# A change to a kernel

A Trainium2 kernel in Tile for eight cores. Each change is traced through the code before it is run; then its result is given, and at the end why.

## The inputs

From the reference program:

~~~python
kernel_name = 'mk_seq_postln_d1_jaxref_r4_790da4'
~~~

The reference program's inputs, by name, type and shape, before any split over the cores:

~~~text
L0_attn_x: bfloat16 [2, 2048, 256]
L0_attn_norm_w: bfloat16 [256]
L0_attn_norm_b: bfloat16 [256]
L0_attn_in_proj_w: bfloat16 [1024, 256]
L0_attn_conv_w: bfloat16 [512, 1, 4]
L0_attn_conv_b: bfloat16 [512]
L0_attn_x_proj_w: bfloat16 [33, 512]
L0_attn_dt_w: bfloat16 [512, 1]
L0_attn_dt_b: bfloat16 [512]
L0_attn_A_log: bfloat16 [512, 16]
L0_attn_D_skip: bfloat16 [512]
L0_attn_out_proj_w: bfloat16 [256, 512]
L0_ffn_router_w: bfloat16 [256, 8]
L0_ffn_router_b: bfloat16 [8]
L0_ffn_w1: bfloat16 [8, 256, 1024]
L0_ffn_b1: bfloat16 [8, 1024]
L0_ffn_w2: bfloat16 [8, 1024, 256]
L0_ffn_b2: bfloat16 [8, 256]
~~~

## The kernel

This version passes the check below. Lines that stand in the diff are not repeated here, as marked.

~~~python
import numpy as np
import ml_dtypes
from concourse import mybir
import concourse.bass as bass
F = mybir.dt.float32
B = mybir.dt.bfloat16
A = mybir.ActivationFunctionType
O = mybir.AluOpType
ALL = [list(range(8))]
NP = 4
T = 128
CAP = 640
NE = 8
def input_shard_spec():
    return {}
def _consts():
# ... lines 17 to 28 stand in the diff
    ones = np.ones((128, 128), np.float32)
    c = np.concatenate([ident, 2 * ident, tri, ones, sel.reshape(128, -1), red.reshape(128, -1), ind.reshape(128, -1)], 1)
    return c.astype(ml_dtypes.bfloat16)
def _percore():
    t = np.zeros((8, 128, 160), np.float32)
    for r in range(8):
        t[r, :, 0] = 1.0 if r > 0 else 0.0
        for q in range(r):
            t[r, q, 32:160] = 1.0
    return t.astype(ml_dtypes.bfloat16)
def kernel(tc, ins, outs):
    nc = tc.nc
    v, s, g, pe = nc.vector, nc.scalar, nc.gpsimd, nc.tensor
    I = {k[3:] if k.startswith("L0_") else k: a[tuple(slice(None) for _ in a.shape)] for k, a in ins.items()}
    pid = nc.sync.partition_id()
    cdram = nc.inline_tensor(_consts(), name="ctab")
    pdram = nc.inline_tensor(_percore(), name="ptab")
    from contextlib import ExitStack
    with ExitStack() as st:
# ... lines 48 to 175 stand in the diff
        for k in range(2):
# ... lines 177 to 386 stand in the diff
~~~

## The check

Each version is built for the chip and then run in the instruction-level simulator with its race detector on. The run must end, and the outputs must be finite and agree with the reference within bounds. A version can fail by a data race, a semaphore race, a deadlock, NaN or inf, wrong values, a read of memory that it has not written, or a refusal by the build. The simulator fills memory that was never written with NaN and refuses most reads of bytes that still belong to an earlier tile. Tile gives a tile its slot at its first write; tiles of one tag take their slots in the order in which the code first writes them, while other ready work may be reordered; a deadlock over slots is found when the kernel is built.

## Change 1, to the kernel above

~~~diff
--- before.py
+++ after.py
@@ -17,12 +17,11 @@
     ident = np.eye(128, dtype=np.float32)
     tri = np.triu(np.ones((128, 128), np.float32))
     sel = np.zeros((128, 8, 128), np.float32)
-    red = np.zeros((128, 8, 2, 128), np.float32)
+    red = np.zeros((128, 8, 192), np.float32)
     for i in range(8):
         for dd in range(8):
             sel[8 * i + dd, i, dd * 16:dd * 16 + 16] = 1
-            for h in range(2):
-                red[dd * 16:dd * 16 + 16, i, h, h * 64 + 8 * i + dd] = 1
+            red[dd * 16:dd * 16 + 16, i, 64 + 8 * i + dd] = 1
     ind = np.zeros((128, 4, 128), np.float32)
     for q in range(4):
         ind[q, q, :] = 1
@@ -48,128 +47,135 @@
         cp = st.enter_context(tc.sbuf_pool(name="const", bufs=1))
         wk = st.enter_context(tc.sbuf_pool(name="work", bufs=2))
         sc = st.enter_context(tc.sbuf_pool(name="scan", bufs=3))
-        prp_ = st.enter_context(tc.sbuf_pool(name="prep", bufs=1))
+        pc3 = st.enter_context(tc.sbuf_pool(name="piece", bufs=3))
+        tp = st.enter_context(tc.sbuf_pool(name="tmp", bufs=1))
         ps_gen = st.enter_context(tc.psum_pool(name="psg", bufs=2))
         ps_rep = st.enter_context(tc.psum_pool(name="psr", bufs=1))
         ps_y = st.enter_context(tc.psum_pool(name="psy", bufs=1))
         ps_h = st.enter_context(tc.psum_pool(name="psh", bufs=2))
         ps_o = st.enter_context(tc.psum_pool(name="pso", bufs=1))
-        xf = I["attn_x"].flatten_outer_dims()
-        xv = xf.rearrange("(p r t) d -> p r t d", p=NP, r=8)
-        x_sb = cp.tile([128, NP, 256], B, name="x_sb")
-        nc.sync.dma_start(x_sb[:, 0, :], xv[0, bass.ds(pid, 1), :, :].rearrange("o t d -> t (o d)"))
-        xh_sb = cp.tile([NP * 3, 256], B, name="xh_sb")
-        prev = (pid + 7) % 8
-        for p in range(NP):
-            if p % 2 == 0:
-                nc.sync.dma_start(xh_sb[3 * p:3 * p + 3, :], xv[p, bass.ds(prev, 1), 125:128, :].rearrange("o t d -> (o t) d"))
-            else:
-                nc.sync.dma_start(xh_sb[3 * p:3 * p + 3, :], xf[bass.ds(pid * 128 + (p * 1024 - 3), 3), :])
-        ct = cp.tile([128, 4 * 128 + 1024 + 2048 + 512], B, name="ct")
-        nc.sync.dma_start(ct[:, :512], cdram[:, :512])
-        ident = ct[:, 0:128]
-        ident2 = ct[:, 128:256]
-        tri = ct[:, 256:384]
-        ones = ct[:, 384:512]
-        sel = ct[:, 512:1536].rearrange("p (i c) -> p i c", i=8)
-        red = ct[:, 1536:3584].rearrange("p (i h c) -> p i h c", i=8, h=2)
-        ind = ct[:, 3584:4096].rearrange("p (q c) -> p q c", q=4)
-        pt = cp.tile([128, 160], B, name="pt")
-        nc.sync.dma_start(pt[:], pdram[bass.ds(pid, 1), :, :].rearrange("o p c -> p (o c)"))
-        pmask = pt[:, 0:1]
-        ltsel = pt[:8, 32:160]
-        wi_n = prp_.tile([128, 8, 256], B, name="wi_n", tag="vv")
-        nc.scalar.dma_start(wi_n[:], I["attn_in_proj_w"].rearrange("(a p) d -> p a d", p=128))
-        nc.sync.dma_start(x_sb[:, 1:, :], xv[1:, bass.ds(pid, 1), :, :].rearrange("p o t d -> t (p o) d"))
-        xw_n = cp.tile([33, 512], B, name="xw_n")
-        nc.scalar.dma_start(xw_n[:], I["attn_x_proj_w"])
-        wo_n = prp_.tile([128, 2, 512], B, name="wo_n", tag="ex")
-        nc.scalar.dma_start(wo_n[:], I["attn_out_proj_w"].rearrange("(b p) c -> p b c", p=128))
-        rows = cp.tile([32, 128], B, name="rows")
-        nc.scalar.dma_start(rows[0:2, :], I["attn_norm_w"].rearrange("(k p) -> k p", p=128))
-        nc.scalar.dma_start(rows[2:4, :], I["attn_norm_b"].rearrange("(k p) -> k p", p=128))
-        nc.scalar.dma_start(rows[4:8, :], I["attn_conv_b"].rearrange("(k p) -> k p", p=128))
-        nc.scalar.dma_start(rows[8:12, :], I["attn_dt_w"].rearrange("(k p) o -> k (p o)", p=128))
-        nc.scalar.dma_start(rows[12:16, :], I["attn_dt_b"].rearrange("(k p) -> k p", p=128))
-        nc.scalar.dma_start(rows[16:20, :], I["attn_D_skip"].rearrange("(k p) -> k p", p=128))
-        al = I["attn_A_log"].rearrange("(a s b d) n -> a s b (d n)", a=4, s=8, b=2)
-        for a in range(4):
-            nc.sync.dma_start(rows[20 + 2 * a:22 + 2 * a, :], al[a, bass.ds(pid, 1), :, :].rearrange("o b f -> (o b) f"))
-        cw_b = cp.tile([128, 4, 4], B, name="cw_b")
-        nc.scalar.dma_start(cw_b[:], I["attn_conv_w"].rearrange("(a p) o k -> p a (o k)", p=128))
-        nc.sync.dma_start(ct[:, 512:], cdram[:, 512:])
-        rw = cp.tile([128, 2, NE], B, name="rw")
-        nc.scalar.dma_start(rw[:], I["ffn_router_w"].rearrange("(k p) e -> p k e", p=128))
-        rb = cp.tile([1, NE], B, name="rb")
-        nc.scalar.dma_start(rb[:], I["ffn_router_b"].rearrange("(o e) -> o e", o=1))
-        bb = cp.tile([64, 2048], B, name="bb")
-        b1 = bb[0:4, :].rearrange("q (e h m) -> q e h m", e=NE, h=2)
-        b2 = bb[32:33, :].rearrange("q (e d) -> q e d", e=NE)
-        nc.scalar.dma_start(b1, I["ffn_b1"].rearrange("e (h q m) -> q e h m", h=2, q=4))
-        nc.scalar.dma_start(b2, I["ffn_b2"].rearrange("(o e) d -> o e d", o=1))
-        w1 = cp.tile([128, NE, 2, 1024], B, name="w1")
-        w2 = cp.tile([128, NE, 8, 256], B, name="w2")
-        for e in range(NE):
-            nc.sync.dma_start(w1[:, e], I["ffn_w1"][e].rearrange("(k p) h -> p k h", p=128))
-            nc.sync.dma_start(w2[:, e], I["ffn_w2"][e].rearrange("(q p) d -> p q d", p=128))
-        eps = cp.tile([128, 1], F, name="eps")
-        v.memset(eps[:], 1e-5)
-        def tr_ps(shape):
-            return ps_gen.tile(shape, B, name="g")
-        pr = tr_ps([128, 32])
-        pe.transpose(pr[:, :28], rows[:28, :], ident[:28, :28])
-        vecs = cp.tile([128, 28], F, name="vecs")
-        v.tensor_copy(vecs[:], pr[:, :28])
-        nw, nb, cb = vecs[:, 0:2], vecs[:, 2:4], vecs[:, 4:8]
-        dtw, dtb, dsk = vecs[:, 8:12], vecs[:, 12:16], vecs[:, 16:20]
-        An = cp.tile([128, 8], F, name="An")
-        s.activation(An[:], vecs[:, 20:28], A.Exp)
+        with tc.manual_schedule(engines={mybir.EngineType.Activation}):
+            _body(tc, nc, I, outs, pid, cdram, pdram, cp, wk, sc, pc3, tp, ps_gen, ps_rep, ps_y, ps_h, ps_o)
+def _body(tc, nc, I, outs, pid, cdram, pdram, cp, wk, sc, pc3, tp, ps_gen, ps_rep, ps_y, ps_h, ps_o):
+    v, s, g, pe = nc.vector, nc.scalar, nc.gpsimd, nc.tensor
+    def setE():
+        s.preload_act_table_set("natural_log_exp_and_others")
+    def setG():
+        s.preload_act_table_set("gelu_and_others")
+    setE()
+    xf = I["attn_x"].flatten_outer_dims()
+    xv = xf.rearrange("(p r t) d -> p r t d", p=NP, r=8)
+    ct = cp.tile([128, 4 * 128 + 1024 + 1536 + 512], B, name="ct")
+    ident, ident2, tri, ones = (ct[:, k * 128:(k + 1) * 128] for k in range(4))
+    sel = ct[:, 512:1536].rearrange("p (i c) -> p i c", i=8)
+    red = ct[:, 1536:3072].rearrange("p (i c) -> p i c", i=8)
+    ind = ct[:, 3072:3584].rearrange("p (q c) -> p q c", q=4)
+    x_sb = cp.tile([128, NP, 256], B, name="x_sb")
+    xh_sb = cp.tile([NP * 3, 256], B, name="xh_sb")
+    vb = cp.tile([128, 16], B, name="vb")
+    cw_b = cp.tile([128, 4, 4], B, name="cw_b")
+    cbr = cp.tile([1, 512], B, name="cbr")
+    dtr = cp.tile([1, 2, 512], B, name="dtr")
+    al_b = cp.tile([128, 4, 2], B, name="al_b")
+    pt = cp.tile([128, 160], B, name="pt")
+    wi_n = wk.tile([128, 8, 256], B, name="wi_n", tag="oa", bufs=1)
+    xw_n = tp.tile([33, 512], B, name="xw_n", tag="dl")
+    wo_n = tp.tile([128, 2, 512], B, name="wo_n", tag="ex")
+    nc.scalar.dma_start(wi_n[:], I["attn_in_proj_w"].rearrange("(a p) d -> p a d", p=128))
+    nc.sync.dma_start(x_sb[:, 0, :], xv[0, bass.ds(pid, 1), :, :].rearrange("o t d -> t (o d)"))
+    nc.scalar.dma_start(ct[:, :512], cdram[:, :512])
+    nc.scalar.dma_start(vb[:, 0:2], I["attn_norm_w"].rearrange("(k p) -> p k", p=128))
+    nc.scalar.dma_start(vb[:, 2:4], I["attn_norm_b"].rearrange("(k p) -> p k", p=128))
+    nc.scalar.dma_start(cw_b[:], I["attn_conv_w"].rearrange("(a p) o k -> p a (o k)", p=128))
+    prev = (pid + 7) % 8
+    nc.sync.dma_start(xh_sb[0:3, :], xv[0, bass.ds(prev, 1), 125:128, :].rearrange("o t d -> (o t) d"))
+    for p in range(1, NP):
+        nc.sync.dma_start(xh_sb[3 * p:3 * p + 3, :], xf[bass.ds(pid * 128 + (p * 1024 - 3), 3), :])
+    nc.sync.dma_start(x_sb[:, 1:, :], xv[1:, bass.ds(pid, 1), :, :].rearrange("p o t d -> t (p o) d"))
+    nc.sync.dma_start(pt[:], pdram[bass.ds(pid, 1), :, :].rearrange("o p c -> p (o c)"))
+    nc.scalar.dma_start(cbr[:], I["attn_conv_b"].rearrange("(o c) -> o c", o=1))
+    nc.scalar.dma_start(xw_n[:], I["attn_x_proj_w"])
+    g.dma_start(dtr[:, 0, :], I["attn_dt_w"].rearrange("c o -> o c"))
+    g.dma_start(dtr[:, 1, :], I["attn_dt_b"].rearrange("(o c) -> o c", o=1))
+    g.dma_start(vb[:, 4:8], I["attn_D_skip"].rearrange("(k p) -> p k", p=128))
+    al = I["attn_A_log"].rearrange("(a s b d) n -> s (d n) a b", a=4, s=8, b=2)
+    nc.sync.dma_start(al_b[:], al[bass.ds(pid, 1)].rearrange("o p a b -> p (o a) b"))
+    nc.sync.dma_start(ct[:, 512:], cdram[:, 512:])
+    g.dma_start(wo_n[:], I["attn_out_proj_w"].rearrange("(b p) c -> p b c", p=128))
+    rw = cp.tile([128, 2, NE], B, name="rw")
+    g.dma_start(rw[:], I["ffn_router_w"].rearrange("(k p) e -> p k e", p=128))
+    rb = cp.tile([1, NE], B, name="rb")
+    g.dma_start(rb[:], I["ffn_router_b"].rearrange("(o e) -> o e", o=1))
+    bb = cp.tile([64, 2048], B, name="bb")
+    b1 = bb[0:4, :].rearrange("q (e h m) -> q e h m", e=NE, h=2)
+    b2 = bb[32:33, :].rearrange("q (e d) -> q e d", e=NE)
+    g.dma_start(b1, I["ffn_b1"].rearrange("e (h q m) -> q e h m", h=2, q=4))
+    g.dma_start(b2, I["ffn_b2"].rearrange("(o e) d -> o e d", o=1))
+    w1 = cp.tile([128, NE, 2, 1024], B, name="w1")
+    w2 = cp.tile([128, NE, 8, 256], B, name="w2")
+    pmask = pt[:, 0:1]
+    ltsel = pt[:8, 32:160]
+    def load_weights(e):
+        nc.sync.dma_start(w1[:, e], I["ffn_w1"][e].rearrange("(k p) h -> p k h", p=128))
+        nc.sync.dma_start(w2[:, e], I["ffn_w2"][e].rearrange("(q p) d -> p q d", p=128))
+    eps = cp.tile([128, 1], F, name="eps")
+    v.memset(eps[:], 1e-5)
+    def tr_ps(shape):
+        return ps_gen.tile(shape, B, name="g")
+    def layer_stats(dst, src, P):
+        st6 = wk.tile([P, 6], F, name="st6")
+        v.bn_stats(st6[:], src)
+        v.bn_aggr(dst, st6[:])
+    mv = cp.tile([128, NP + 1, 2], F, name="mv")
+    rs = cp.tile([128, NP + 1], F, name="rs")
+    v.memset(mv[:], 1.0)
+    layer_stats(mv[:, 0, :], x_sb[:, 0, :], 128)
+    layer_stats(mv[:NP * 3, NP, :], xh_sb[:], NP * 3)
+    s.activation(rs[:, 0:1], mv[:, 0, 1:2], A.Ln, bias=eps[:])
+    s.activation(rs[:, 0:1], rs[:, 0:1], A.Exp, scale=-0.5)
+    for p in range(1, NP):
+        layer_stats(mv[:, p, :], x_sb[:, p, :], 128)
+    s.activation(rs[:, 1:], mv[:, 1:, 1], A.Ln, bias=eps[:])
+    s.activation(rs[:, 1:], rs[:, 1:], A.Exp, scale=-0.5)
+    vf = cp.tile([128, 4], F, name="vf")
+    v.tensor_copy(vf[:], vb[:, 0:4])
+    nw, nb = vf[:, 0:2], vf[:, 2:4]
+    wiT = cp.tile([128, 2, 1024], B, name="wiT")
+    for hh in range(2):
+        for k in range(2):
+            pw = tr_ps([128, 4, 128])
+            for a in range(4):
+                pe.transpose(pw[:, a, :], wi_n[:, hh * 4 + a, k * 128:(k + 1) * 128], ident)
+            v.tensor_scalar(wiT[:, k, hh * 512:(hh + 1) * 512], pw[:].rearrange("p a c -> p (a c)"), 1.0 if hh == 0 else 0.5, None, O.mult)
+    v.tensor_scalar(cw_b[:], cw_b[:], 0.5, None, O.mult)
+    diag = cp.tile([128, 16, 128], B, name="diag")
+    v.tensor_tensor(diag[:], ident[:, None, :].broadcast_to([128, 16, 128]),
+                    cw_b[:].rearrange("p a k -> p (a k)")[:, :, None].broadcast_to([128, 16, 128]), O.mult)
+    v.tensor_scalar(cbr[:], cbr[:], 0.5, None, O.mult)
+    xwT = cp.tile([128, 4, 33], B, name="xwT")
+    px = tr_ps([128, 4, 64])
+    for a in range(4):
+        pe.transpose(px[:, a, :33], xw_n[:, a * 128:(a + 1) * 128], ident[:33, :33])
+    v.tensor_copy(xwT[:], px[:, :, :33])
+    wx = cp.tile([128, 4, 2, 128], B, name="wx")
+    for q in range(2):
+        for a in range(4):
+            g.tensor_copy(wx[:, a, q, :].rearrange("p (d n) -> p d n", d=8),
+                          xwT[:, a, None, 1 + 16 * q:17 + 16 * q].broadcast_to([128, 8, 16]))
+    An = cp.tile([128, 8], F, name="An")
+    woT = cp.tile([128, 4, 256], B, name="woT")
+    def late_prep():
+        s.activation(An[:], al_b[:].rearrange("p a b -> p (a b)"), A.Exp)
         v.tensor_scalar(An[:], An[:], -1.0, None, O.mult)
-        cwf = cp.tile([128, 4, 4], F, name="cwf")
-        v.tensor_copy(cwf[:], cw_b[:])
-        wiT = cp.tile([128, 2, 1024], B, name="wiT")
-        for k in range(2):
-            for hh in range(2):
-                pw = tr_ps([128, 4, 128])
-                for a in range(4):
-                    pe.transpose(pw[:, a, :], wi_n[:, hh * 4 + a, k * 128:(k + 1) * 128], ident)
-                v.tensor_copy(wiT[:, k, hh * 512:(hh + 1) * 512], pw[:].rearrange("p a c -> p (a c)"))
-        diag = cp.tile([128, 4, 4, 128], B, name="diag")
-        for a in range(4):
-            for k in range(4):
-                v.tensor_scalar(diag[:, a, k, :], ident, cwf[:, a, k:k + 1], None, O.mult)
-        xwT = cp.tile([128, 4, 33], B, name="xwT")
-        px = tr_ps([128, 4, 64])
-        for a in range(4):
-            pe.transpose(px[:, a, :33], xw_n[:, a * 128:(a + 1) * 128], ident[:33, :33])
-        v.tensor_copy(xwT[:], px[:, :, :33])
-        wx = cp.tile([128, 4, 3, 128], B, name="wx")
-        for a in range(4):
-            v.tensor_copy(wx[:, a, 0, :].rearrange("p (d n) -> p d n", d=8), xwT[:, a, None, 1:17].broadcast_to([128, 8, 16]))
-            v.tensor_copy(wx[:, a, 1, :].rearrange("p (d n) -> p d n", d=8), xwT[:, a, None, 17:33].broadcast_to([128, 8, 16]))
-            v.tensor_copy(wx[:, a, 2, :], xwT[:, a, 0:1].broadcast_to([128, 128]))
-        woT = cp.tile([128, 4, 256], B, name="woT")
         for b in range(2):
             pw = tr_ps([128, 4, 128])
             for a in range(4):
                 pe.transpose(pw[:, a, :], wo_n[:, b, a * 128:(a + 1) * 128], ident)
             v.tensor_copy(woT[:, :, b * 128:(b + 1) * 128], pw[:])
-        def rstd_of(mv_var, n, name):
-            P = mv_var.shape[0]
-            r = wk.tile([P, n], F, name=name)
-            s.activation(r[:], mv_var, A.Ln, bias=eps[:P])
-            s.activation(r[:], r[:], A.Exp, scale=-0.5)
-            return r
-        def layer_stats(dst, src, P):
-            st6 = wk.tile([P, 6], F, name="st6")
-            v.bn_stats(st6[:], src)
-            v.bn_aggr(dst, st6[:])
-        mvh = cp.tile([NP * 3, 2], F, name="mvh")
-        layer_stats(mvh[:], xh_sb[:], NP * 3)
-        rsh = rstd_of(mvh[:, 1:2], 1, "rsh")
-        xnh = cp.tile([NP * 3, 256], B, name="xnh")
-        v.tensor_scalar(xnh[:], xh_sb[:], mvh[:, 0:1], rsh[:], O.subtract, O.mult)
-        hT = cp.tile([128, 2, NP * 3], B, name="hT")
+    xnh = cp.tile([NP * 3, 256], B, name="xnh")
+    hT = cp.tile([128, 2, NP * 3], B, name="hT")
+    def halo():
+        v.tensor_scalar(xnh[:], xh_sb[:], mv[:NP * 3, NP, 0:1], rs[:NP * 3, NP:NP + 1], O.subtract, O.mult)
         ph = tr_ps([128, 2, 16])
         for k in range(2):
             pe.transpose(ph[:, k, :NP * 3], xnh[:, k * 128:(k + 1) * 128], ident[:NP * 3, :NP * 3])
@@ -177,210 +183,268 @@
             v.tensor_scalar(hT[:, k, :], ph[:, k, :NP * 3], nw[:, k:k + 1], nb[:, k:k + 1], O.mult, O.add)
         for p in (0, 2):
             v.tensor_tensor(hT[:, :, 3 * p:3 * p + 3], hT[:, :, 3 * p:3 * p + 3], pmask[:, :, None].broadcast_to([128, 2, 3]), O.mult)
-        PIECE = {}
-        def pre(pl):
-            n = len(pl)
-            p0 = pl[0]
-            N = n * 128
-            mv = cp.tile([128, n, 2], F, name=f"mv{p0}")
-            for j, p in enumerate(pl):
-                layer_stats(mv[:, j, :], x_sb[:, p, :], 128)
-            rs = rstd_of(mv[:, :, 1], n, f"rs{p0}")
-            xn = prp_.tile([128, n, 256], B, name="xn")
-            xT = prp_.tile([128, 2, n, 131], B, name="xT")
-            for j, p in enumerate(pl):
-                v.tensor_scalar(xn[:, j, :], x_sb[:, p, :], mv[:, j, 0:1], rs[:, j:j + 1], O.subtract, O.mult)
-                pw = tr_ps([128, 2, 128])
+    PIECE = [dict() for _ in range(NP)]
+    def preA(p):
+        d = PIECE[p]
+        xn = tp.tile([128, 256], B, name="xn")
+        v.tensor_scalar(xn[:], x_sb[:, p, :], mv[:, p, 0:1], rs[:, p:p + 1], O.subtract, O.mult)
+        pw = tr_ps([128, 2, 128])
+        for k in range(2):
+            pe.transpose(pw[:, k, :], xn[:, k * 128:(k + 1) * 128], ident)
+        xT = tp.tile([128, 2, 131], B, name="xT")
+        for k in range(2):
+            s.activation(xT[:, k, 3:131], pw[:, k, :], A.Identity, bias=nb[:, k:k + 1], scale=nw[:, k:k + 1])
+        v.tensor_copy(xT[:, :, 0:3], hT[:, :, 3 * p:3 * p + 3])
+        xi = tp.tile([128, 4, 131], B, name="xi")
+        for a2 in range(2):
+            pi = ps_gen.tile([128, 2, 131], F, name="g")
+            for b in range(2):
+                a = 2 * a2 + b
                 for k in range(2):
-                    pe.transpose(pw[:, k, :], xn[:, j, k * 128:(k + 1) * 128], ident)
-                for k in range(2):
-                    s.activation(xT[:, k, j, 3:131], pw[:, k, :], A.Identity, bias=nb[:, k:k + 1], scale=nw[:, k:k + 1])
+                    pe.matmul(pi[:, b], wiT[:, k, a * 128:(a + 1) * 128], xT[:, k], start=(b == 0 and k == 0), stop=(b == 1 and k == 1))
+            s.activation(xi[:, 2 * a2:2 * a2 + 2], pi[:], A.Copy)
+        pcv = ps_gen.tile([128, 4, 128], F, name="g")
+        for a in range(4):
+            pe.matmul(pcv[:, a], cbr[:, a * 128:(a + 1) * 128], ones[0:1, :], start=a == 0, stop=False)
+            for k in range(4):
+                pe.matmul(pcv[:, a], diag[:, 4 * a + k, :], xi[:, a, k:k + 128], start=False, stop=(a == 3 and k == 3))
+        th = tp.tile([128, 4, 128], B, name="th")
+        s.activation(th[:], pcv[:], A.Tanh)
+        xc = tp.tile([128, 4, 128], B, name="xc")
+        v.scalar_tensor_tensor(xc[:], th[:], 1.0, pcv[:], O.add, O.mult)
+        pz = ps_gen.tile([128, 4, 128], F, name="g")
+        for a in range(4):
             for k in range(2):
-                v.tensor_copy(xT[:, k, :, 0:3], hT[:, k, 3 * p0:3 * (p0 + n)].rearrange("p (n c) -> p n c", n=n))
-            xi = prp_.tile([128, 4, n, 131], B, name="xi")
-            sz = cp.tile([128, 4, n, 128], B, name=f"sz{p0}")
-            xc = cp.tile([128, 4, n, 128], B, name=f"xc{p0}")
+                pe.matmul(pz[:, a], wiT[:, k, 512 + a * 128:512 + (a + 1) * 128], xT[:, k, 3:131], start=(a == 0 and k == 0), stop=(a == 3 and k == 1))
+        thz = tp.tile([128, 4, 128], B, name="thz")
+        s.activation(thz[:], pz[:], A.Tanh)
+        sz = pc3.tile([128, 4, 128], B, name="sz")
+        v.scalar_tensor_tensor(sz[:], thz[:], 1.0, pz[:], O.add, O.mult)
+        px0 = ps_gen.tile([1, 128], F, name="g")
+        for a in range(4):
+            pe.matmul(px0[:], xwT[:, a, 0:1], xc[:, a], start=a == 0, stop=a == 3)
+        xr = tp.tile([1, 128], B, name="xr")
+        v.tensor_copy(xr[:], px0[:])
+        bc = tp.tile([128, 2, 128], B, name="bc")
+        pb = ps_gen.tile([128, 2, 128], F, name="g")
+        for w in range(2):
             for a in range(4):
-                pi = ps_gen.tile([128, n, 131], F, name="g")
-                for k in range(2):
-                    pe.matmul(pi[:], wiT[:, k, a * 128:(a + 1) * 128], xT[:, k], start=k == 0, stop=k == 1)
-                v.tensor_copy(xi[:, a], pi[:])
-                pc = ps_gen.tile([128, n, 128], F, name="g")
-                for k in range(4):
-                    pe.matmul(pc[:], diag[:, a, k, :], xi[:, a, :, k:k + 128], start=k == 0, stop=k == 3)
-                s.activation(xc[:, a], pc[:], A.Silu, bias=cb[:, a:a + 1])
-            for a in range(4):
-                pz = ps_gen.tile([128, n, 128], F, name="g")
-                for k in range(2):
-                    pe.matmul(pz[:], wiT[:, k, 512 + a * 128:512 + (a + 1) * 128], xT[:, k, :, 3:131], start=k == 0, stop=k == 1)
-                s.activation(sz[:, a], pz[:], A.Silu)
-            bc = cp.tile([128, n, 2, 128], B, name=f"bc{p0}")
-            vv = prp_.tile([128, 4, n, 128], F, name="vv", tag="vv")
-            for w in (2, 0, 1):
-                pb = ps_gen.tile([128, n, 128], F, name="g")
-                for a in range(4):
-                    pe.matmul(pb[:], wx[:, a, w, :], xc[:, a], start=a == 0, stop=a == 3)
-                if w == 2:
-                    for a in range(4):
-                        v.tensor_scalar(vv[:, a], pb[:], dtw[:, a:a + 1], dtb[:, a:a + 1], O.mult, O.add)
-                else:
-                    v.tensor_copy(bc[:, :, w, :], pb[:])
-            ex = prp_.tile([128, 4, n, 128], B, name="ex", tag="ex")
-            s.activation(ex[:], vv[:], A.Abs)
-            s.activation(ex[:], ex[:], A.Exp, scale=-1.0)
-            s.activation(ex[:], ex[:], A.Ln, bias=1.0)
-            dl = prp_.tile([128, 4, n, 128], B, name="dl")
-            dxs = prp_.tile([128, n, 4, 128], B, name="dxs")
-            for a in range(4):
-                v.scalar_tensor_tensor(dl[:, a], vv[:, a], 0.0, ex[:, a], O.max, O.add)
-            for a in range(4):
-                v.tensor_tensor(dxs[:, :, a, :], dl[:, a], xc[:, a], O.mult)
-            bca = cp.tile([128, 8, n, 2, 128], B, name=f"bca{p0}")
-            dla = cp.tile([64, 8, n, 128], B, name=f"dla{p0}")
-            dxa = [cp.tile([64, 8, 128], B, name=f"dxa{p}") for p in pl]
-            with tc.collective(replica_groups=ALL, shared_outs=[bca[:], dla[:]] + [d[:] for d in dxa], sems=2 + n) as cc:
-                i1 = cc.remote_dma_broadcast_einops(
-                    dla[:].rearrange("p r n t -> p r (n t)"), dl[:].rearrange("p a n t -> p a (n t)"),
-                    remote_sem=cc.sems[0], rearrange="R (S j) a f -> S (a j) R f", sizes={"S": 8, "j": 16})
-                i2 = [cc.remote_dma_broadcast_einops(
-                    dxa[j][:], dxs[:, j], remote_sem=cc.sems[2 + j],
-                    rearrange="R (S j) a f -> S (a j) R f", sizes={"S": 8, "j": 16}) for j in range(n)]
-                i0 = cc.remote_dma_broadcast_einops(
-                    bca[:].rearrange("p r n q t -> p r (n q t)"), bc[:].rearrange("p n q t -> p (n q t)"),
-                    remote_sem=cc.sems[1], repeat="R p f -> S p R f")
-                cc.wait_inc(cc.sems[0], i1, acquire=[dla[:]])
-                for j in range(n):
-                    cc.wait_inc(cc.sems[2 + j], i2[j], acquire=[dxa[j][:]])
-                cc.wait_inc(cc.sems[1], i0, acquire=[bca[:]])
-            for a in range(4):
-                v.tensor_scalar(xc[:, a], xc[:, a], dsk[:, a:a + 1], None, O.mult)
-            for j, p in enumerate(pl):
-                PIECE[p] = (dla, dxa[j], bca, sz, xc, j)
-        hlast = [None] * 8
-        def scan(p):
-            dla, dxa, bca, sz, xcD, j = PIECE[p]
-            py = ps_y.tile([128, 8, 64], F, name="py")
-            for i in range(8):
-                dx = sc.tile([128, 8, 128], B, name="dx")
-                nc.sync.dma_start(dx[:].rearrange("p r t -> p (r t)"), dxa[8 * i:8 * i + 8].rearrange("p r t -> p (r t)")[:, None].broadcast_to([8, 16, 1024]))
-                prp = ps_rep.tile([128, 2, 4, 128], F, name="rep")
-                for h in range(2):
-                    pe.matmul(prp[:, h], sel[:64, i, :], dla[:, 4 * h:4 * h + 4, j, :], start=True, stop=True)
-                da = sc.tile([128, 1024], B, name="da")
-                s.activation(da[:], prp[:].rearrange("p h r t -> p (h r t)"), A.Exp, scale=An[:, i:i + 1])
-                b = sc.tile([128, 1024], B, name="b")
-                b3 = b[:].rearrange("p (r t) -> p r t", r=8)
-                eng = g if i % 4 != 3 else v
-                eng.tensor_tensor(b3, dx[:], bca[:, :, j, 0, :], O.mult)
-                h_ = sc.tile([128, 1024], B, name="h")
-                init = 0.0 if p % 2 == 0 else hlast[i]
-                v.tensor_tensor_scan(h_[:], da[:], b[:], init, O.mult, O.add)
+                pe.matmul(pb[:, w], wx[:, a, w, :], xc[:, a], start=(w == 0 and a == 0), stop=(w == 1 and a == 3))
+        v.tensor_copy(bc[:], pb[:])
+        d.update(xc=xc, xr=xr, bc=bc, sz=sz)
+    def preB(p):
+        d = PIECE[p]
+        xc, xr, bc = d["xc"], d["xr"], d["bc"]
+        pv = ps_gen.tile([128, 4, 128], F, name="g")
+        for a in range(4):
+            pe.matmul(pv[:, a], dtr[:, 0, a * 128:(a + 1) * 128], xr[:], start=a == 0, stop=False)
+            pe.matmul(pv[:, a], dtr[:, 1, a * 128:(a + 1) * 128], ones[0:1, :], start=False, stop=a == 3)
+        ex = tp.tile([128, 4, 128], F, name="ex")
+        s.activation(ex[:], pv[:], A.Abs)
+        s.activation(ex[:], ex[:], A.Exp, scale=-1.0)
+        s.activation(ex[:], ex[:], A.Ln, bias=1.0)
+        dl = tp.tile([128, 4, 128], B, name="dl")
+        v.scalar_tensor_tensor(dl[:], pv[:], 0.0, ex[:], O.max, O.add)
+        dxs = tp.tile([128, 4, 128], B, name="dxs")
+        v.tensor_tensor(dxs[:], dl[:], xc[:], O.mult)
+        bca = pc3.tile([128, 8, 2, 128], B, name="bca")
+        dla = pc3.tile([64, 8, 128], B, name="dla")
+        dxa = pc3.tile([64, 8, 128], B, name="dxa")
+        with tc.collective(replica_groups=ALL, shared_outs=[bca[:], dla[:], dxa[:]], sems=3) as cc:
+            i0 = cc.remote_dma_broadcast_einops(bca[:].rearrange("p r q t -> p r (q t)"), bc[:].rearrange("p q t -> p (q t)"),
+                                                remote_sem=cc.sems[0], repeat="R p f -> S p R f")
+            pat = dict(rearrange="R (S j) a f -> S (a j) R f", sizes={"S": 8, "j": 16})
+            i1 = cc.remote_dma_broadcast_einops(dla[:], dl[:], remote_sem=cc.sems[1], **pat)
+            i2 = cc.remote_dma_broadcast_einops(dxa[:], dxs[:], remote_sem=cc.sems[2], **pat)
+            cc.wait_inc(cc.sems[0], i0, acquire=[bca[:]])
+            cc.wait_inc(cc.sems[1], i1, acquire=[dla[:]])
+            cc.wait_inc(cc.sems[2], i2, acquire=[dxa[:]])
+        xcD = pc3.tile([128, 4, 128], B, name="xcD")
+        g.tensor_tensor(xcD[:], xc[:], vb[:, 4:8, None].broadcast_to([128, 4, 128]), O.mult)
+        d.update(bca=bca, dla=dla, dxa=dxa, xcD=xcD)
+    def scanE(p):
+        d = PIECE[p]
+        d["da"], d["b"] = [], []
+        for i in range(8):
+            dx = sc.tile([128, 8, 128], B, name="dx")
+            nc.sync.dma_start(dx[:].rearrange("p r t -> p (r t)"),
+                              d["dxa"][8 * i:8 * i + 8].rearrange("p r t -> p (r t)")[:, None].broadcast_to([8, 16, 1024]))
+            prp = ps_rep.tile([128, 2, 4, 128], F, name="rep")
+            for h in range(2):
+                pe.matmul(prp[:, h], sel[:64, i, :], d["dla"][:, 4 * h:4 * h + 4, :], start=True, stop=True)
+            da = sc.tile([128, 1024], B, name="da", bufs=8)
+            s.activation(da[:], prp[:].rearrange("p h r t -> p (h r t)"), A.Exp, scale=An[:, i:i + 1])
+            b = sc.tile([128, 1024], B, name="b")
+            eng = g if i % 4 != 3 else v
+            eng.tensor_tensor(b[:].rearrange("p (r t) -> p r t", r=8), dx[:], d["bca"][:, :, 0, :], O.mult)
+            d["da"].append(da)
+            d["b"].append(b)
+    hlast = [None] * 8
+    def scanD(p):
+        d = PIECE[p]
+        py = ps_y.tile([128, 8, 64], F, name="py")
+        for i in range(8):
+            h_ = sc.tile([128, 1024], B, name="h", bufs=2)
+            v.tensor_tensor_scan(h_[:], d["da"][i][:], d["b"][i][:], 0.0 if p % 2 == 0 else hlast[i], O.mult, O.add)
+            if p % 2 == 0:
                 hlast[i] = cp.tile([128, 1], F, name=f"hl{p}_{i}")[:]
                 g.tensor_copy(hlast[i], h_[:, 1023:1024])
-                hc = sc.tile([128, 8, 128], B, name="hc", bufs=2)
-                v.tensor_tensor(hc[:], h_[:].rearrange("p (r t) -> p r t", r=8), bca[:, :, j, 1, :], O.mult)
-                for h in range(2):
-                    pe.matmul(py[:], red[:, i, h, :], hc[:, :, 64 * h:64 * h + 64], start=(i == 0 and h == 0), stop=(i == 7 and h == 1))
-            ysb = wk.tile([128, 8, 64], B, name="ysb")
-            s.activation(ysb[:], py[:], A.Copy)
-            ya = wk.tile([128, 8, 64], B, name="ya")
-            with tc.collective(replica_groups=ALL, shared_outs=[ya[:]], sems=1) as cc:
-                (r0,) = cc.sems
-                inc = cc.remote_dma_broadcast_einops(
-                    ya[:], ysb[:], remote_sem=r0, rearrange="R (c j) S t -> S (R j) c t", sizes={"j": 16})
-                cc.wait_inc(r0, inc, acquire=[ya[:]])
-            return ya
-        cnts = []
-        def post(p, ya):
-            dla, dxa, bca, sz, xcD, j = PIECE[p]
-            gt = wk.tile([128, 4, 128], B, name="gt")
+            hc = sc.tile([128, 8, 128], B, name="hc", bufs=2)
+            v.tensor_tensor(hc[:], h_[:].rearrange("p (r t) -> p r t", r=8), d["bca"][:, :, 1, :], O.mult)
             for h in range(2):
-                v.tensor_tensor(gt[:, :, 64 * h:64 * h + 64], ya[:, 4 * h:4 * h + 4, :], xcD[:, :, j, 64 * h:64 * h + 64], O.add)
-            v.tensor_tensor(gt[:], gt[:], sz[:, :, j, :], O.mult)
-            pa = ps_gen.tile([128, 256], F, name="g")
-            pe.matmul(pa[:], ident2, x_sb[:, p, :], start=True, stop=False)
-            for a in range(4):
-                pe.matmul(pa[:], gt[:, a, :], woT[:, a, :], start=False, stop=a == 3)
-            mv = wk.tile([128, 2], F, name="mvp")
-            layer_stats(mv[:], pa[:], 128)
-            rs = rstd_of(mv[:, 1:2], 1, "rsp")
-            x1 = wk.tile([128, 256], B, name="x1")
-            v.tensor_scalar(x1[:], pa[:], mv[:, 0:1], rs[:], O.subtract, O.mult)
-            pw = tr_ps([128, 2, 128])
-            for k in range(2):
-                pe.transpose(pw[:, k, :], x1[:, k * 128:(k + 1) * 128], ident)
-            x1T = wk.tile([128, 2, 128], B, name="x1T")
-            v.tensor_copy(x1T[:], pw[:])
-            pl_ = ps_gen.tile([128, NE], F, name="g")
-            pe.matmul(pl_[:], ones[0:1, :], rb[:], start=True, stop=False)
-            for k in range(2):
-                pe.matmul(pl_[:], x1T[:, k, :], rw[:, k, :], start=False, stop=k == 1)
-            lg = wk.tile([128, NE], F, name="lg")
-            v.tensor_copy(lg[:], pl_[:])
-            m8 = wk.tile([128, 8], F, name="m8")
-            v.max(m8[:], lg[:])
-            top = wk.tile([128, 8], F, name="top")
-            v.tensor_copy(top[:], m8[:, 0:1].broadcast_to([128, 8]))
-            v.tensor_copy(top[:, 1:2], m8[:, 1:2])
-            mk = wk.tile([128, NE], B, name="mk")
-            v.tensor_scalar(mk[:], lg[:], m8[:, 1:2], None, O.is_ge)
-            pcn = ps_gen.tile([1, NE], F, name="g")
-            pe.matmul(pcn[:], ones[:, 0:1], mk[:], start=True, stop=True)
-            cn = wk.tile([1, NE], B, name="cn")
-            v.tensor_copy(cn[:], pcn[:])
-            ca = cp.tile([8, NE], B, name=f"ca{p}")
-            with tc.collective(replica_groups=ALL, shared_outs=[ca[:]], sems=1) as cc:
-                (r0,) = cc.sems
-                inc = cc.remote_dma_broadcast_einops(ca[:], cn[:], remote_sem=r0, repeat="R o e -> S (R o) e")
-                cc.wait_inc(r0, inc, acquire=[ca[:]])
-            cnts.append(ca)
-            nm = wk.tile([128, 1], F, name="nm")
-            v.tensor_scalar(nm[:], m8[:, 0:1], -1.0, None, O.mult)
-            sm = wk.tile([128, 1], F, name="sm")
-            ge = wk.tile([128, NE], F, name="ge")
-            s.activation(ge[:], lg[:], A.Exp, bias=nm[:], accum_out=sm[:])
-            rc = wk.tile([128, 1], F, name="rc")
-            v.reciprocal(rc[:], sm[:])
-            gm = wk.tile([128, NE], F, name="gm")
-            v.scalar_tensor_tensor(gm[:], ge[:], rc[:], mk[:], O.mult, O.mult)
-            pp = ps_gen.tile([128, NE], F, name="g")
-            pe.matmul(pp[:], tri, mk[:], start=True, stop=False)
-            for q in range(p):
-                pe.matmul(pp[:], ones[:8, :], cnts[q][:], start=False, stop=False)
-            pe.matmul(pp[:], ltsel, ca[:], start=False, stop=True)
-            w = wk.tile([128, NE], F, name="w")
-            v.scalar_tensor_tensor(w[:], pp[:], CAP + 0.5, gm[:], O.is_lt, O.mult)
-            acc = wk.tile([128, 256], F, name="acc")
-            for e in range(NE):
-                po = ps_o.tile([128, 256], F, name="po")
-                pe.matmul(po[:], ones[32:33, :], b2[:, e, :], start=True, stop=False)
-                for h in range(2):
-                    phh = ps_h.tile([128, 4, 128], F, name="ph")
-                    pe.matmul(phh[:], b1[:, e, h, :], ind[:4], start=True, stop=False)
-                    for q in range(4):
-                        for k in range(2):
-                            c = (h * 4 + q) * 128
-                            pe.matmul(phh[:, q, :], w1[:, e, k, c:c + 128], x1T[:, k, :], start=False, stop=(q == 3 and k == 1))
-                    hs = wk.tile([128, 4, 128], B, name="hs", bufs=4)
-                    s.activation(hs[:], phh[:], A.Gelu)
-                    for q in range(4):
-                        pe.matmul(po[:], hs[:, q, :], w2[:, e, h * 4 + q, :], start=False, stop=(h == 1 and q == 3))
-                v.scalar_tensor_tensor(acc[:], po[:], w[:, e:e + 1], x1[:] if e == 0 else acc[:], O.mult, O.add)
-            mv2 = wk.tile([128, 2], F, name="mv2")
-            layer_stats(mv2[:], acc[:], 128)
-            rs2 = rstd_of(mv2[:, 1:2], 1, "rs2")
-            ot = wk.tile([128, 256], B, name="ot")
-            v.tensor_scalar(ot[:], acc[:], mv2[:, 0:1], rs2[:], O.subtract, O.mult)
-            oa = wk.tile([128, 8, 256], B, name="oa", bufs=1)
-            with tc.collective(replica_groups=ALL, shared_outs=[oa[:]], sems=1) as cc:
-                (r0,) = cc.sems
-                inc = cc.remote_dma_broadcast_einops(oa[:], ot[:], remote_sem=r0, repeat="R p f -> S p R f")
-                cc.wait_inc(r0, inc, acquire=[oa[:]])
-            of = outs[0][:, :, :].flatten_outer_dims().rearrange("(p r t) d -> p t r d", p=NP, r=8)
-            nc.sync.dma_start(of[p], oa[:])
-        pre([0])
-        pre([1, 2, 3])
-        yas = {}
-        for p in range(NP):
-            ya = scan(p)
-            post(p, ya)
+                pe.matmul(py[:], red[:, i, 64 - 64 * h:192 - 64 * h], hc[:, :, 64 * h:64 * h + 64], start=(i == 0 and h == 0), stop=(i == 7 and h == 1))
+        d["py"] = py
+    cnts = []
+    def post1(p):
+        d = PIECE[p]
+        ysb = wk.tile([128, 8, 64], B, name="ysb")
+        s.activation(ysb[:], d["py"][:], A.Copy)
+        ya = wk.tile([128, 8, 64], B, name="ya")
+        with tc.collective(replica_groups=ALL, shared_outs=[ya[:]], sems=1) as cc:
+            (r0,) = cc.sems
+            inc = cc.remote_dma_broadcast_einops(
+                ya[:], ysb[:], remote_sem=r0, rearrange="R (c j) S t -> S (R j) c t", sizes={"j": 16})
+            cc.wait_inc(r0, inc, acquire=[ya[:]])
+        gt = wk.tile([128, 4, 128], B, name="gt")
+        for h in range(2):
+            v.tensor_tensor(gt[:, :, 64 * h:64 * h + 64], ya[:, 4 * h:4 * h + 4, :], d["xcD"][:, :, 64 * h:64 * h + 64], O.add)
+        v.tensor_tensor(gt[:], gt[:], d["sz"][:], O.mult)
+        pa = ps_gen.tile([128, 256], F, name="g")
+        pe.matmul(pa[:], ident2, x_sb[:, p, :], start=True, stop=False)
+        for a in range(4):
+            pe.matmul(pa[:], gt[:, a, :], woT[:, a, :], start=False, stop=a == 3)
+        mvp = wk.tile([128, 2], F, name="mvp")
+        layer_stats(mvp[:], pa[:], 128)
+        r1 = wk.tile([128, 1], F, name="r1")
+        s.activation(r1[:], mvp[:, 1:2], A.Ln, bias=eps[:])
+        s.activation(r1[:], r1[:], A.Exp, scale=-0.5)
+        x1 = wk.tile([128, 256], B, name="x1")
+        v.tensor_scalar(x1[:], pa[:], mvp[:, 0:1], r1[:], O.subtract, O.mult)
+        pw = tr_ps([128, 2, 128])
+        for k in range(2):
+            pe.transpose(pw[:, k, :], x1[:, k * 128:(k + 1) * 128], ident)
+        x1T = wk.tile([128, 2, 128], B, name="x1T")
+        v.tensor_copy(x1T[:], pw[:])
+        pl_ = ps_gen.tile([128, NE], F, name="g")
+        pe.matmul(pl_[:], ones[0:1, :], rb[:], start=True, stop=False)
+        for k in range(2):
+            pe.matmul(pl_[:], x1T[:, k, :], rw[:, k, :], start=False, stop=k == 1)
+        lg = wk.tile([128, NE], F, name="lg")
+        v.tensor_copy(lg[:], pl_[:])
+        m8 = wk.tile([128, 8], F, name="m8")
+        v.max(m8[:], lg[:])
+        mk = wk.tile([128, NE], B, name="mk")
+        v.tensor_scalar(mk[:], lg[:], m8[:, 1:2], None, O.is_ge)
+        pcn = ps_gen.tile([1, NE], F, name="g")
+        pe.matmul(pcn[:], ones[:, 0:1], mk[:], start=True, stop=True)
+        cn = wk.tile([1, NE], B, name="cn")
+        v.tensor_copy(cn[:], pcn[:])
+        ca = cp.tile([8, NE], B, name=f"ca{p}")
+        with tc.collective(replica_groups=ALL, shared_outs=[ca[:]], sems=1) as cc:
+            (r0,) = cc.sems
+            inc = cc.remote_dma_broadcast_einops(ca[:], cn[:], remote_sem=r0, repeat="R o e -> S (R o) e")
+            cc.wait_inc(r0, inc, acquire=[ca[:]])
+        cnts.append(ca)
+        nm = wk.tile([128, 1], F, name="nm")
+        v.tensor_scalar(nm[:], m8[:, 0:1], -1.0, None, O.mult)
+        sm = wk.tile([128, 1], F, name="sm")
+        ge = wk.tile([128, NE], F, name="ge")
+        s.activation(ge[:], lg[:], A.Exp, bias=nm[:], accum_out=sm[:])
+        rc = wk.tile([128, 1], F, name="rc")
+        v.reciprocal(rc[:], sm[:])
+        gm = wk.tile([128, NE], F, name="gm")
+        v.scalar_tensor_tensor(gm[:], ge[:], rc[:], mk[:], O.mult, O.mult)
+        pp = ps_gen.tile([128, NE], F, name="g")
+        pe.matmul(pp[:], tri, mk[:], start=True, stop=False)
+        for q in range(p):
+            pe.matmul(pp[:], ones[:8, :], cnts[q][:], start=False, stop=False)
+        pe.matmul(pp[:], ltsel, ca[:], start=False, stop=True)
+        w = wk.tile([128, NE], F, name="w")
+        v.scalar_tensor_tensor(w[:], pp[:], CAP + 0.5, gm[:], O.is_lt, O.mult)
+        d.update(x1=x1, x1T=x1T, w=w)
+    def moeG(p):
+        d = PIECE[p]
+        d["hs"] = []
+        for e in range(NE):
+            for h in range(2):
+                phh = ps_h.tile([128, 4, 128], F, name="ph")
+                pe.matmul(phh[:], b1[:, e, h, :], ind[:4], start=True, stop=False)
+                for q in range(4):
+                    for k in range(2):
+                        c = (h * 4 + q) * 128
+                        pe.matmul(phh[:, q, :], w1[:, e, k, c:c + 128], d["x1T"][:, k, :], start=False, stop=(q == 3 and k == 1))
+                hs = wk.tile([128, 4, 128], B, name="hs", bufs=16)
+                s.activation(hs[:], phh[:], A.Gelu)
+                d["hs"].append(hs)
+    def moeE(p):
+        d = PIECE[p]
+        acc = wk.tile([128, 256], F, name="acc")
+        for e in range(NE):
+            po = ps_o.tile([128, 256], F, name="po")
+            pe.matmul(po[:], ones[32:33, :], b2[:, e, :], start=True, stop=False)
+            for h in range(2):
+                for q in range(4):
+                    pe.matmul(po[:], d["hs"][2 * e + h][:, q, :], w2[:, e, h * 4 + q, :], start=False, stop=(h == 1 and q == 3))
+            v.scalar_tensor_tensor(acc[:], po[:], d["w"][:, e:e + 1], d["x1"][:] if e == 0 else acc[:], O.mult, O.add)
+        mv2 = wk.tile([128, 2], F, name="mv2")
+        layer_stats(mv2[:], acc[:], 128)
+        r2 = wk.tile([128, 1], F, name="r2")
+        s.activation(r2[:], mv2[:, 1:2], A.Ln, bias=eps[:])
+        s.activation(r2[:], r2[:], A.Exp, scale=-0.5)
+        ot = wk.tile([128, 256], B, name="ot")
+        v.tensor_scalar(ot[:], acc[:], mv2[:, 0:1], r2[:], O.subtract, O.mult)
+        oa = wk.tile([128, 8, 256], B, name="oa", bufs=1)
+        with tc.collective(replica_groups=ALL, shared_outs=[oa[:]], sems=1) as cc:
+            (r0,) = cc.sems
+            inc = cc.remote_dma_broadcast_einops(oa[:], ot[:], remote_sem=r0, repeat="R p f -> S p R f")
+            cc.wait_inc(r0, inc, acquire=[oa[:]])
+        of = outs[0][:, :, :].flatten_outer_dims().rearrange("(p r t) d -> p t r d", p=NP, r=8)
+        nc.sync.dma_start(of[p], oa[:])
+    halo()
+    setG()
+    preA(0)
+    setE()
+    preB(0)
+    setG()
+    preA(1)
+    setE()
+    preB(1)
+    late_prep()
+    scanE(0)
+    for e in range(NE // 2):
+        load_weights(e)
+    setG()
+    preA(2)
+    setE()
+    preB(2)
+    scanD(0)
+    scanE(1)
+    for e in range(NE // 2, NE):
+        load_weights(e)
+    scanD(1)
+    post1(0)
+    setG()
+    moeG(0)
+    preA(3)
+    setE()
+    preB(3)
+    moeE(0)
+    scanE(2)
+    scanD(2)
+    post1(1)
+    setG()
+    moeG(1)
+    setE()
+    moeE(1)
+    scanE(3)
+    scanD(3)
+    post1(2)
+    setG()
+    moeG(2)
+    setE()
+    moeE(2)
+    post1(3)
+    setG()
+    moeG(3)
+    setE()
+    moeE(3)
~~~

### Trace

1. The diff, hunk by hunk.
- `_consts`: `red` shrinks from `[128,8,2,128]` to `[128,8,192]`, a sliding window with its column at `64 + 8*i + dd`; `ct` becomes 3584 columns.
- Pools: `prep` goes; `piece` (bufs=3) and `tmp` (bufs=1) come. The body runs under `tc.manual_schedule(engines={Activation})`, with table sets preloaded by hand.
- Loads: `rows` and its transpose go; `vb`, `cbr`, `dtr`, `al_b` come. `wi_n` takes tag `oa`, `xw_n` tag `dl`, `wo_n` tag `ex`.
- Prep: stats for all pieces into `mv`/`rs`; 0.5 folded into `wiT`, `cw_b`, `cbr`; `An` and `woT` move into `late_prep()`.
- `pre` splits into `preA`/`preB`, `scan` into `scanE`/`scanD`, `post` into `post1`/`moeG`/`moeE`, followed by a new call order.

2. `red`. For h=0 the slice is `64:192`, so the one lands at column 8i+dd. For h=1 it is `0:128`, so it lands at 64+8i+dd. At i=7, dd=7 these are 63 and 127. This equals the old `h * 64 + 8 * i + dd`. `ct` has 512+1024+1536+512 columns, and `ind` at 3072:3584 fits.

3. SiLU by tanh. With pcv = c/2, `(tanh(c/2)+1)*c/2` is c·sigmoid(c). `cw_b` and `cbr` are both halved before use, and `diag` is built from the halved `cw_b`. For z, `wiT` columns 512 and up carry 0.5 through `hh == 1`. The values agree.

4. PSUM. `psg` has 2 slots of one bank: `[128,4,128]` F is 2048 bytes and `[128,2,131]` F is 1048. `psr` is 4096 bytes, two banks; `psy` 1, `psh` 2, `pso` 1. The total is 8 banks. In `pcv`, `start` is set only on a==0 and the later columns are disjoint. The Trainium skill's PSUM page says a first matmul without the flag overwrites where the bits were cleared, so the four column groups are sound.

5. SBUF, in bytes per partition, small tiles rounded to 32. Const 96896 (`w1`, `w2` 65536; `ct` 7168; `bb`, `wiT`, `diag` 12288; the rest 11904). Work 32704 (`hs` 16384, `oa` 4096, the rest 12224). Scan 6144+16384+6144+4096+4096 = 36864. Piece 3·10240 = 30720. Tmp 10048. The sum is 207232, against about 212992 usable (208 KiB). It fits.

6. `b` has 3 slots, and `scanE(0)` makes 8 tiles before `scanD(0)` reads any. Does b[3] wedge? Its slot is freed by the scan of i=0, which needs only da[0] and b[0]. VectorE and GpSimd are not in the manual set, so that scan may move ahead of b[3]. `da` has 8 slots, so the eight `A.Exp` instructions on the ordered Activation stream do not need a `b`. This closes by reordering.

7. `py` has one slot, and `scanD(1)` precedes `post1(0)`. The release of py(0) is the `ysb` copy on Activation, which follows the `scanE(1)` exps. Those need the da slots that the scans of `scanD(0)` free, and nothing of `scanD(1)`. The copy can therefore run, and PE gives py(1) its slot afterwards. No cycle.

8. Tag `oa`: `wi_n` is read by the `wiT` transposes before any `moeE`. Tag `dl`: `xw_n` is read by the `px` transposes before `preB(0)` writes `dl`. Both release in time.

9. Tag `ex`, pool `tmp`, bufs=1. The writes in code order are the DMA `g.dma_start(wo_n[:], ...)` first, then `s.activation(ex[:], pv[:], A.Abs)` in `preB(0)`. The readers of `wo_n` are `pe.transpose(pw[:, a, :], wo_n[:, b, ...], ident)`, inside `late_prep()`, called after `preB(1)`. `ex = tp.tile([128, 4, 128], F, name="ex")` has variable and name `ex`, so it shares that single slot. Thus the Abs of `preB(0)` must wait for eight transposes traced two stages later.

10. Can those transposes be reordered ahead, as PE is not manually scheduled? Their data, `wo_n` and `ident`, are ready early, and they do not need the `An` exp. But `pw = tr_ps([128, 4, 128])` is a tile of tag `g` in `ps_gen`, with two slots, first written in code order. Before it come `pv` of `preB(0)`, then in `preA(1)` `pw`, `pi` twice, `pcv`, `pz`, `px0`, `pb`, then `pv` of `preB(1)`.

11. Slots by hand. `pv`(0) takes one `g` slot; its readers are the Abs and the `scalar_tensor_tensor` into `dl`, which needs `ex`. The Abs is held, so `pv`(0) keeps its slot. `preA(1)`'s `pw` may take the other slot and be transposed. It is released only by `s.activation(xT[:, k, 3:131], pw[:, k, :], A.Identity, ...)`.

12. Could that Identity run before the Abs? Activation is the engine placed under `manual_schedule`; its stream keeps code order, with the Abs of `preB(0)` ahead of `setG()` and `preA(1)`. Suppose even that it could run: tag order still requires `pv`(1) before the `late_prep` `pw`. `pv`(1) needs `xr`, hence `xc`(1). `xc` has one slot, still read by `dxs` of `preB(0)`, which needs `dl` and so `ex`. The cycle survives this relaxation.

13. The cycle is: ex(0) waits for the release of `wo_n`; that waits for the `late_prep` transposes; they wait for a `g` slot and for earlier `g` tiles; these wait for the Abs that writes ex(0). The old code transposed `wo_n` before the first `pre([0])`, so the shared tag was harmless there.

14. Remaining places, briefly. For `sz`, `bca` and `xcD` with 3 slots, piece 3 follows `post1(0)` and `scanD(0)`, so those release. `hs` has 16 slots: `moeG(1)` follows `moeE(0)`. The GpSimd operands in `wx`, `xcD` and `hlast` are all in SBUF, which suits the skill's rule that GpSimd cannot reach PSUM.

15. Forecast. Steps 9 to 13 give a wait cycle that needs no particular timing: a one-slot tag held by `wo_n` until after `preB(1)`, while `preB(0)` needs it. It should be met while slots are allocated, at build, before any run could show races or values. No printed line refuses the kernel earlier. Deadlock is expected.

Verdict before the run: it deadlocks (chance of passing: 4 in 100).

### Result

The version deadlocked.

~~~text
concourse.bass_interp.DeadlockException: Deadlock detected!
Tile ph_961 (needed by I-962, InstMatmult from kernel.py::371) is waiting for a slot of tag 'ph' (without tag= or offset=, a tile's tag is its name) of pool 'psh' (bufs=2); all of that tag's slots are held by ph_937, ph_949.
Tile po_1250 (needed by I-1251, InstMatmult from kernel.py::384) is waiting for a slot of tag 'po' (without tag= or offset=, a tile's tag is its name) of pool 'pso' (bufs=1); all of that tag's slots are held by po_1239.
Tile ex_342 (needed by I-343, InstActivation from kernel.py::243) is waiting for a slot of tag 'ex' (without tag= or offset=, a tile's tag is its name) of pool 'tmp' (bufs=1); all of that tag's slots are held by wo_n_140.
Tile xn_1129 (needed by I-1130, InstTensorScalarPtr from kernel.py::190) is waiting for a slot of tag 'xn' (without tag= or offset=, a tile's tag is its name) of pool 'tmp' (bufs=1); all of that tag's slots are held by xn_569.
If the tiles on a line above must be live at the same time, raise bufs= for their tag or give some of them another tag.
Core 0, ins I-344, InstActivation from kernel.py::244 deadlocked waiting for instruction I-343, InstActivation from kernel.py::243 to complete in instruction I-344
Core 0, ins I-345, InstActivation from kernel.py::245 deadlocked waiting for instruction I-344, InstActivation from kernel.py::244 to complete in instruction I-345
Core 0, ins I-347, InstTensorScalarPtr from kernel.py::247 deadlocked waiting for instruction I-345, InstActivation from kernel.py::245 to complete in instruction I-347
Core 0, ins I-347, InstTensorScalarPtr from kernel.py::247 deadlocked waiting for instruction I-343, InstActivation from kernel.py::243 to complete in instruction I-347
Core 0, ins I-349, InstTensorTensor from kernel.py::249 deadlocked waiting for instruction I-347, InstTensorScalarPtr from kernel.py::247 to complete in instruction I-349
[cut]
~~~

## Trying a fix

Steps 9 to 13 found this. The message's `ex_342`, needed by I-343 (line 243), is the Abs of `preB(0)`; `wo_n_140` holds the one slot until the `late_prep()` transposes. The repair can place `wo_n` under a tag whose next tile is first written after those transposes.

~~~diff
--- before.py
+++ after.py
@@ -81,5 +81,5 @@
     wi_n = wk.tile([128, 8, 256], B, name="wi_n", tag="oa", bufs=1)
     xw_n = tp.tile([33, 512], B, name="xw_n", tag="dl")
-    wo_n = tp.tile([128, 2, 512], B, name="wo_n", tag="ex")
+    wo_n = sc.tile([128, 2, 512], B, name="wo_n", tag="dx")
     nc.scalar.dma_start(wi_n[:], I["attn_in_proj_w"].rearrange("(a p) d -> p a d", p=128))
     nc.sync.dma_start(x_sb[:, 0, :], xv[0, bass.ds(pid, 1), :, :].rearrange("o t d -> t (o d)"))
~~~

`wo_n` and `dx` are both 2048 bytes, so no space is added. Tag `dx` has three slots and its next tile comes in `scanE(0)`, after `late_prep()`, so `ex` no longer waits for a transpose. The `ph`, `po` and `xn` lines look like followers of the held Activation stream. What remains is a fault hidden so far: the three `b` slots need scans moved ahead, and the collectives have not yet been run. Chance of passing: 77 in 100.

The patched version was refused by the build.

~~~text
ValueError: Unable to balance aps with more than 3 dims for APs al_b_136 and L0_attn_A_log with shapes [128, 8, 1, 1] and [128, 4, 2, 1]; aps [[8, 128], [1, 8], [1, 1], [1, 1]] and [[1, 128], [2048, 4], [128, 2], [1, 1]]
Generated at kernel.py:102
ant_traceback:   File "test.py", line 543, in test_kernel
_ret = kernel(tc, ins, outs)
File "kernel.py", line 58, in kernel
_body(tc, nc, I, outs, pid, cdram, pdram, cp, wk, sc, pc3, tp, ps_gen, ps_rep, ps_y, ps_h, ps_o)
File "kernel.py", line 102, in _body
nc.sync.dma_start(al_b[:], al[bass.ds(pid, 1)].rearrange("o p a b -> p (o a) b"))
[cut]
~~~

### A second try, on top of the first

The run shows the `ex` deadlock gone; a second fault that it hid now shows. The build refuses line 102, the load of `al_b` from `L0_attn_A_log`. In the view of `al`, (d n) has step 1 and count 128, a has step 2048 and count 4, b has step 128 and count 2. Steps 2048 and 128 do not merge, and with the unit element that makes four dims, against a limit of three. The destination merges a and b into 8. The change set this off when it dropped `rows` for a partition-major load. The repair needs fewer dims per DMA. One DMA per a leaves 128 partitions and 2 elements, the form already used for `vb[:, 0:2]`. The other new loads, of `vb`, `dtr`, `cbr` and `wo_n`, stay within three dims.

~~~diff
--- before.py
+++ after.py
@@ -100,5 +100,6 @@
     g.dma_start(vb[:, 4:8], I["attn_D_skip"].rearrange("(k p) -> p k", p=128))
     al = I["attn_A_log"].rearrange("(a s b d) n -> s (d n) a b", a=4, s=8, b=2)
-    nc.sync.dma_start(al_b[:], al[bass.ds(pid, 1)].rearrange("o p a b -> p (o a) b"))
+    for a in range(4):
+        nc.sync.dma_start(al_b[:, a, :], al[bass.ds(pid, 1), :, a, :].rearrange("o p b -> p (o b)"))
     nc.sync.dma_start(ct[:, 512:], cdram[:, 512:])
     g.dma_start(wo_n[:], I["attn_out_proj_w"].rearrange("(b p) c -> p b c", p=128))
~~~

Each DMA now has source dims 128, 2 and 1 with steps 1, 128 and 1, and fills two adjacent elements of `al_b` per partition. The four together fill all eight, so `An[:, i]` still finds i at 2a+b. No tile grows. The new risk is small: three more DMAs and a register offset as before. Simulation has not been reached yet, so values and semaphores of the reordered collectives remain open. Chance of passing: 77 in 100.

The patched version passed the check.

The runs confirm both repairs: after the first patch the deadlock is gone, and after the second the whole check passes, though the patched version was not run on a chip. Both cure their faults. `wo_n` gives up the loan of `ex` and borrows one of three `dx` slots until `late_prep()`; the `al_b` load becomes four DMAs. A tag of its own for `wo_n` would cost 2048 bytes, which step 5's total leaves room for.

## Why change 1 failed

The rule for the deadlock is Tile's: tiles of one tag share its `bufs` slots, in code order of their first writes. In the kernel before the change `wo_n` also had tag `ex`, but its transposes preceded `pre([0])`.

The second rule is the build's, from its message: the two sides of a DMA must balance within three dims. The old load kept a and the strided b apart from the contiguous (d n): for each a it copied b as rows and (d n) as one run, which is two dims.

On a chip. The build stops while the instructions are being ordered, so no program exists and nothing reaches a chip.

The trace in hindsight. The forecast was right, and step 9 decided it; steps 11 to 13 hold too.

Step 5 holds on a recount: the rest of const is 11904 (`x_sb` 2048, `xnh` and `xh_sb` 1024, `cbr` 1024, `dtr` 2048, `wx` 2048, `woT` 2048, thirty-three small tiles 1664), so const is 96896 and the sum 207232; it fits.

Step 6's "This closes by reordering" and step 7's "No cycle" are borne out by the patched version, which leaves `b` and `py` as they are.

The trace did not count the dims of the new loads, so the refusal of the `al_b` DMA stayed unseen until the deadlock was cured. It did not alter the verdict, since the deadlock is met first.

To carry over. When a one-slot tag lends its space to a staged weight and the weight's last reader is moved later, check that this reader can still run before the next tile of that tag is first written. If it now comes later in code order, it must be free to move ahead: neither its data, nor its engine's order, nor the slots that it writes may wait on that tile. When a load is turned partition-major, also count, on each side of the DMA, the dims that do not merge, with the unit element that a strided last dim adds.
